# A change to a kernel

A Trainium2 kernel in raw Bass. Each change is traced through the code before it is run; then its result is given, and at the end why.

## The inputs

From the reference program:

~~~python
kernel_name = 'mk_macaron_d1_jaxref_r4_401141'
_drawn_inputs = setup_inputs
def setup_inputs(seed: int=0):
    np.random.seed(seed)
    _w = jnp.asarray
    def _L0_attn_setup():
        import jax, jax.numpy as jnp
        import numpy as np
        B, L, D, H = (2, 512, 256, 16)
        d = D // H
        key = jax.random.key(seed)
        ks = jax.random.split(key, 6)
        X = jax.random.normal(ks[0], (B, L, D), dtype=jnp.float32)
        scale = 0.02
        Wq = scale * jax.random.normal(ks[1], (D, D), dtype=jnp.float32)
        Wk = scale * jax.random.normal(ks[2], (D, D), dtype=jnp.float32)
        Wv = scale * jax.random.normal(ks[3], (D, D), dtype=jnp.float32)
        Wc = scale * jax.random.normal(ks[4], (D, D), dtype=jnp.float32)
        Ltri = scale * jax.random.normal(ks[5], (H, d, d), dtype=jnp.float32)
        return {'X': X, 'Wq': Wq, 'Wk': Wk, 'Wv': Wv, 'Wc': Wc, 'Ltri': Ltri}
    _L0_attn_in = _L0_attn_setup()
    def _L0_ffn_setup():
        import math
        import jax, jax.numpy as jnp
        import numpy as np
        TOP_K = 2
        CAP_FACTOR = 1.25
        CLAMP = 10000.0
        key = jax.random.key(seed)
        k1, k2, k3, k4, k5 = jax.random.split(key, 5)
        B, S, D, F, E = (4, 512, 256, 1024, 8)
        std = 0.02
        return {'x': jax.random.normal(k1, (B, S, D), dtype=jnp.float32), 'Wr': jax.random.normal(k2, (D, E), dtype=jnp.float32) * std, 'W1': jax.random.normal(k3, (E, D, F), dtype=jnp.float32) * std, 'W3': jax.random.normal(k4, (E, D, F), dtype=jnp.float32) * std, 'W2': jax.random.normal(k5, (E, F, D), dtype=jnp.float32) * std}
    _L0_ffn_in = _L0_ffn_setup()
    _d = {'L0_attn_X': _L0_attn_in['X'], 'L0_attn_Wq': _L0_attn_in['Wq'], 'L0_attn_Wk': _L0_attn_in['Wk'], 'L0_attn_Wv': _L0_attn_in['Wv'], 'L0_attn_Wc': _L0_attn_in['Wc'], 'L0_attn_Ltri': _L0_attn_in['Ltri'], 'L0_ffn_Wr': _L0_ffn_in['Wr'], 'L0_ffn_W1': _L0_ffn_in['W1'], 'L0_ffn_W3': _L0_ffn_in['W3'], 'L0_ffn_W2': _L0_ffn_in['W2']}
    _x0 = _d['L0_attn_X']
    _d['L0_attn_X'] = jax.random.normal(jax.random.fold_in(jax.random.key(seed), 1), (4, 2048, 256), dtype=_x0.dtype)
    del _x0
    return _d
def setup_inputs(seed=0):
    import zlib
    import numpy as np
    out = dict(_drawn_inputs(seed))
    spreads = {}
    factors = {'L0_attn_Wq': 3.036,
     'L0_attn_Wk': 2.973,
     'L0_attn_Wv': 3.026,
     'L0_attn_Wc': 2.998,
     'L0_attn_Ltri': 4.086,
     'L0_ffn_Wr': 12.063,
     'L0_ffn_W1': 3.937,
     'L0_ffn_W3': 3.898,
     'L0_ffn_W2': 3.884}
    for name, (base, spread) in spreads.items():
        noise = np.random.default_rng([zlib.crc32(name.encode()), seed]).standard_normal(out[name].shape)
        drawn = base * np.exp(spread * noise) if base else spread * noise
        out[name] = jnp.asarray(drawn.astype(out[name].dtype))
    for name, factor in factors.items():
        out[name] = (out[name] * factor).astype(out[name].dtype)
    return out
~~~

## The kernel

This version passes the check below. Parts that the changes do not touch are left out, as marked.

~~~python
from contextlib import ExitStack
import concourse.bass as bass
from concourse import mybir
F32 = mybir.dt.float32
F32R = mybir.dt.float32r
BF16 = mybir.dt.bfloat16
I32 = mybir.dt.int32
U32 = mybir.dt.uint32
ALU = mybir.AluOpType
ACT = mybir.ActivationFunctionType
AX_X = mybir.AxisListType.X
P = 128
T = 4 * 2048
D = 256
KD = D // P
E = 8
TOPK = 2
F = 1024
KF = F // P
CAP = -(-T * TOPK * 5 // (4 * E))
H = 16
HD = D // H
HH = P // HD
TS = 256
TPE = CAP // TS
MIN_TILES = 2
SLOTS = E * CAP
FJ = KF // 2
WCOLS = KD * 2 * F + KF * D
W2AT = KD * 2 * F
# ... lines 31 to 48 stand in the diff
        return
    eng.wait_ge(sem, value)
def wait_alone(eng, sem, value, passed):
    eng.wait_ge(sem, value)
    eng.sem_inc(passed, 1)
# ... lines 54 to 57 left out
class Memory:
    def __init__(self, nc, ctx, prefix):
        self.nc, self.ctx, self.prefix = nc, ctx, prefix
    def sb(self, name, shape, dt=F32):
        return self.ctx.enter_context(self.nc.sbuf_tensor(self.prefix + name, shape, dt))
    def ps(self, name):
        return self.ctx.enter_context(self.nc.psum_tensor(self.prefix + name, [P, 512], F32))
    def sem(self, name):
        return self.ctx.enter_context(self.nc.semaphore(self.prefix + name))
# ... lines 67 to 79 left out
class Norm:
    def __init__(self, m, name, n):
        self.n = n
        self.stats = m.sb(name + "_stats", [P, n, 6])
        self.mv = m.sb(name + "_mv", [P, n, 2])
        self.var = m.sb(name + "_var", [P, n])
        self.rstd = m.sb(name + "_rstd", [P, n])
        self.seed = m.sb(name + "_seed", [P, n], I32)
        self.shift = m.sb(name + "_shift", [P, n])
    def statistics(self, dve, src, c):
        dve.bn_stats(self.stats[:, c, :], src)
    def deviation(self, dve):
        dve.drain()
        for c in range(self.n):
            dve.bn_aggr(self.mv[:, c, :], self.stats[:, c, :])
        dve.drain()
        dve.tensor_scalar(self.var[:], self.mv[:, :, 1], EPS, None, ALU.add)
        dve.drain()
        inverse_root(dve, self.rstd[:], self.seed[:], self.var[:])
    def moments(self, dve, done):
        self.deviation(dve)
        dve.scalar_tensor_tensor(self.shift[:], self.mv[:, :, 0], -1.0, self.rstd[:], ALU.mult, ALU.mult).then_inc(done, 1)
    def scaled(self, act, src, dst, done):
        for c in range(self.n):
            ins = act.activation(dst[:, c, :], src(c), ACT.Identity, scale=self.rstd[:, c:c + 1],
                                 bias=self.shift[:, c:c + 1])
            if c % 2 == 1:
                ins.then_inc(done, 1)
    def run(self, dve, src, dst, done):
        for c in range(self.n):
            self.statistics(dve, src(c), c)
        self.deviation(dve)
        for c in range(self.n):
            ins = dve.tensor_scalar(dst[:, c, :], src(c), self.mv[:, c, 0:1], self.rstd[:, c:c + 1],
                                    ALU.subtract, ALU.mult)
# ... lines 115 to 122 stand in the diff
            self.xnT = m.sb("r_xnT", [P, KD, n * P])
        self.lg = m.sb("r_lg", [P, n, E])
# ... lines 125 to 132 left out
        self.prob = m.sb("r_prob", [P, n, TOPK])
# ... lines 134 to 136 left out
        self.slot = m.sb("r_slot", [P, n, TOPK], I32)
        self.row = m.sb("r_row", [P, n, TOPK], I32)
# ... lines 139 to 148 stand in the diff
        self.turned = m.sem("r_turned")
# ... lines 150 to 152 left out
        self.exp_ready = m.sem("r_exp_ready")
# ... lines 154 to 163 stand in the diff
        dve.nop().then_inc(self.seen_ready, 1)
    def transposes(self, pe, g, xn):
        for b in range(self.n // 2):
            pe.wait_ge(self.xn_ready, self.n // 2 * g + b + 1)
            if b >= len(self.turn_banks):
                pe.wait_ge(self.xnT_ready, self.n // 2 * g + b + 1 - len(self.turn_banks))
            bank = self.turn_banks[b % len(self.turn_banks)]
            for c in range(2):
                for h in range(KD):
                    at = (h * 2 + c) * P
# ... lines 174 to 224 left out
    def ranks(self, pe, g):
# ... lines 226 to 229 left out
        for c in range(1, n):
            pe.matmul(out[:, c:n, :], self.k.ones[:],
# ... lines 232 to 240 stand in the diff
        dve.tensor_tensor(self.pos[:], self.rank_out(),
                          self.k.region[:].unsqueeze(1).broadcast_to([P, n, E]), ALU.add).then_inc(self.rank_read, 1)
        dve.tensor_reduce(self.more[:], self.chosen[:].rearrange("p c e -> p e c"), AX_X, ALU.add)
        dve.drain()
        dve.tensor_tensor(self.seen[:], self.seen[:], self.more[:], ALU.add).then_inc(self.seen_ready, 1)
        dve.tensor_tensor(self.ohpos[:], self.oh[:], self.pos[:].unsqueeze(2).broadcast_to([P, n, TOPK, E]), ALU.mult)
        dve.wait_ge(self.exp_ready, g + 1)
        dve.tensor_scalar(self.den[:], self.exp[:], 1.0, 1e-12, ALU.add, ALU.add)
        dve.drain()
# ... lines 250 to 257 stand in the diff
        dve.drain()
# ... lines 259 to 281 stand in the diff
        pe.matmul(self.rank_bank[:, self.RANK_AT:self.RANK_AT + E], self.k.ones[:], self.seen[:], start=True, stop=True).then_inc(self.count_made, 1)
# ... lines 283 to 289 stand in the diff
        dve.drain()
        dve.tensor_scalar(cnti, cnti, TS.bit_length() - 1, None, ALU.logical_shift_right)
        dve.drain()
        dve.tensor_scalar(cnt, cnti, float(MIN_TILES), None, ALU.max)
        dve.drain()
        dve.tensor_copy(ntile[:], cnt)
        dve.tensor_tensor_scan(scan, cnt, zero, 0.0, ALU.add, ALU.add)
        dve.memset(first_tile[:, 0:1], 0.0)
        dve.drain()
        dve.tensor_copy(first_tile[:, 1:E + 1], scan)
class Setup:
    def __init__(self, m, k, inputs, bank_b, bank_m):
        self.k, self.inputs, self.pb, self.pm = k, inputs, bank_b, bank_m
        self.raw_qk = m.sb("su_raw_qk", [P, KD, 2 * D])
        self.raw_vr = m.sb("su_raw_vr", [P, KD, WV])
        self.wc_ext = m.sb("su_wc_ext", [P, KD, WV])
        self.wcn = m.sb("su_wcn", [P, KD, D])
        self.lt = m.sb("su_lt", [P, KD, HD])
        self.low = m.sb("su_low", [P, P])
        self.mean = m.sb("su_mean", [P, P])
        self.lbd = m.sb("su_lbd", [P, KD, P])
# ... lines 311 to 316 stand in the diff
        self.wcr_made, self.wcr_ready = m.sem("su_wcr_made"), m.sem("su_wcr_ready")
        self.fold_made = m.sem("su_fold_made")
# ... lines 319 to 332 left out
    def make_masks(self, pool):
# ... lines 334 to 339 left out
        pool.iota(k.expert_i[:], pattern=[[1, E]], base=0, channel_multiplier=0)
        pool.iota(k.region_i[:], pattern=[[CAP, E]], base=0, channel_multiplier=0)
# ... lines 342 to 347 stand in the diff
                           base=0, pattern=[[-1, P]], channel_multiplier=1)
        pool.affine_select(out=k.before[:], in_=k.before[:], compare_op=ALU.is_ge, fill=0.0,
                           base=-1, pattern=[[1, P]], channel_multiplier=-1)
        pool.affine_select(out=k.causal[:], in_=k.causal[:], compare_op=ALU.is_ge, fill=0.0,
                           base=0, pattern=[[1, P]], channel_multiplier=-1)
        pool.affine_select(out=k.heads[:], in_=k.heads[:], compare_op=ALU.is_ge, fill=0.0,
                           base=0, pattern=[[-HD, HH]], channel_multiplier=1).then_inc(masks0, 1)
        pool.wait_ge(masks0, 2)
        pool.affine_select(out=k.heads[:], in_=k.heads[:], compare_op=ALU.is_ge, fill=0.0,
                           base=HD - 1, pattern=[[HD, HH]], channel_multiplier=-1).then_inc(masks0, 1)
        pool.wait_ge(masks0, 3)
        pool.tensor_copy(k.same_head[:].rearrange("p (h e) -> p h e", e=HD),
                         k.heads[:].unsqueeze(2).broadcast_to([P, HH, HD])).then_inc(self.masks, 1)
    def numbers(self, dve):
        k = self.k
# ... lines 363 to 372 stand in the diff
        dve.tensor_tensor(self.low[:], k.causal[:], k.same_head[:], ALU.mult)
        dve.drain()
# ... lines 375 to 424 left out
def load_expert(sp, w, e, raw, raw_loaded, n):
    w1, w3, w2 = w
    pick = (lambda t: t[e]) if isinstance(e, int) else (lambda t: t[bass.ds(e, 1)].rearrange("o a b -> (o a) b"))
    for q in range(PIECES):
        wait(sp, raw_loaded[q % 2], 16 * (PIECES // 2 * n + q // 2))
        if q * PIECE < W2AT:
            kk, col = divmod(q * PIECE, 2 * F)
            src = pick(w1 if col < F else w3)[kk * P:(kk + 1) * P, col % F:col % F + PIECE]
            dst = piece(raw, q)
        else:
            row = (q * PIECE - W2AT) // D * P
            src = pick(w2)[row:row + PIECE // D * P, :].rearrange("(k p) d -> p k d", p=P)
            dst = piece(raw, q).rearrange("p (k d) -> p k d", d=D)
        sp.dma_start(dst, src).then_inc(raw_loaded[q % 2], 16)
def wait_raw(eng, raw_loaded, n, q=None):
    if q is None:
        for b in range(2):
# ... lines 442 to 464 stand in the diff
        def group(t, g):
            return t[g] if isinstance(g, int) else t[bass.ds(g, 1)].rearrange("o p c d -> p (o c) d")
        def rounds(eng, step):
            for s in range(2):
                step(s, s, 0)
            with eng.Fori(1, GR // 2) as i:
                for s in range(2):
                    step(2 * i + s, s, i)
        with nc.Block() as block:
            @block.sync
            def _(sp):
# ... lines 476 to 491 left out
                sp.wait_ge(w_low, 1)
                load_expert(sp, w, 1, raw, raw_loaded, 1)
                wait_raw(sp, raw_loaded, 1)
# ... lines 495 to 507 stand in the diff
                    act.dma_start(group(xn_g, g), xn[s][:]).then_inc(xn_stored[s], 16)
# ... lines 509 to 519 stand in the diff
            @block.vector
# ... lines 521 to 541 stand in the diff
                su.spread_tri(dve)
                step(0, 0, 0)
# ... lines 544 to 547 left out
                step(GR - 2, 0, GR // 2 - 1, last=True)
                step(GR - 1, 1, GR // 2 - 1, last=True)
# ... lines 550 to 570 stand in the diff
                su.column_means(pe)
                step(1, 1, 0)
                su.heads(pe)
                with pe.Fori(1, GR // 2) as i:
                    for s in range(2):
# ... lines 576 to 588 stand in the diff
        y_token = m.sb("y_token", [P, 2], I32)
# ... lines 590 to 596 left out
        ps1 = [m.ps(f"ps1_{b}") for b in range(2)]
# ... lines 598 to 604 stand in the diff
        x_loaded = m.sem("x_loaded")
# ... lines 606 to 629 left out
        def first_of(t):
            return isinstance(t, int)
# ... lines 632 to 639 stand in the diff
                    sp.wait_ge(w_low, PIECES * (e + 2))
                    load_expert(sp, w, e + 2, raw, raw_loaded, e + loaded)
                sp.wait_ge(w_low, PIECES * E)
                load_expert(sp, w, 0, raw, raw_loaded, loaded + E - 2)
                wait_raw(sp, raw_loaded, loaded + E - 2)
            @block.gpsimd
            def _(pool):
                def gather():
                    for sub in range(2):
                        pool.indirect_dma_start(
                            xrow[:, sub, :], None, xn,
                            bass.IndirectOffsetOnAxis(ap=token[:, sub:sub + 1], axis=0),
                            bounds_check=ROWS - 1, oob_is_err=True).then_inc(x_loaded, 16)
                def add():
                    for sub in range(2):
                        pool.indirect_dma_start(
                            acc, bass.IndirectOffsetOnAxis(ap=y_token[:, sub:sub + 1], axis=0),
# ... lines 657 to 665 stand in the diff
                    pool.tensor_copy(y_weight[:], held_weight[:])
                    pool.tensor_copy(y_token[:], held_token[:]).then_inc(y_meta, 1)
# ... lines 668 to 675 stand in the diff
                    wait_alone(pool, y_meta, g + 1, k.passed)
                    hold(at)
                    wait_alone(pool, y_kept, g + 1, k.passed)
# ... lines 679 to 681 left out
                pool.tensor_copy(held_token[:], k.spare[:])
                pool.tensor_copy(y_token[:], k.spare[:]).then_inc(held, 1)
# ... lines 684 to 690 stand in the diff
                gather()
                add_last(n)
                wait_alone(pool, y_meta, n + 1, k.passed)
                wait_alone(pool, y_kept, n + 1, k.passed)
                add()
                wait_alone(pool, y_added, 32 * n + 64, k.passed)
                wait_alone(pool, x_loaded, 32 * n + 32, k.passed)
            @block.tensor
            def _(pe):
                pe.nop().then_inc(x_turned, 1)
                pe.nop().then_inc(y_made, 1)
                def turn(n_loaded):
# ... lines 703 to 777 left out
            def _(dve):
# ... lines 779 to 788 left out
                def tile(e, s, t, g):
                    for j in range(FJ):
# ... lines 791 to 794 left out
                        at = slice(j * 512, (j + 1) * 512)
                        dve.tensor_tensor(h[1][:, at], hid[:, j % 2, :], h[0][:, at].bitcast(F32),
                                          ALU.subtract).then_inc(h_ready, 1)
# ... lines 798 to 801 left out
                    if first_of(t):
                        for q in range(before_y[0], PIECES):
# ... lines 804 to 810 stand in the diff
        x1 = m.sb("x1", [P, 3, MG, D])
# ... lines 812 to 819 left out
        prob = [m.sb(f"prob{b}", [P, 4, 4, P]) for b in range(2)]
# ... lines 821 to 825 left out
        norm1 = [Norm(m, f"n1{b}", MG) for b in range(2)]
# ... lines 827 to 833 stand in the diff
        xt_made = m.sem("xt_made")
# ... lines 835 to 841 left out
        v_kept = m.sem("v_kept")
# ... lines 843 to 850 left out
        xn2_made = m.sem("xn2_made")
# ... lines 852 to 859 stand in the diff
            return (CB - 1) * (n // CB) + n % CB
        with nc.Block() as block:
            @block.sync
            def _(sp):
                def load(g):
                    sp.dma_start(x1[:, g % 3], x1_g[g]).then_inc(x_loaded[g % 3], 16)
                for g in range(3):
                    load(g)
                for g in range(MGS):
# ... lines 869 to 873 left out
                    sp.dma_start(xn_g[g], xn2[:, g % 2]).then_inc(xn2_stored[g % 2], 16)
                for b in range(2):
                    sp.wait_ge(x2_stored[b], 16 * (MGS // 2))
                    sp.wait_ge(xn2_stored[b], 16 * (MGS // 2))
            @block.gpsimd
            def _(pool):
# ... lines 880 to 888 stand in the diff
                    if n % MG == 0:
                        pe.wait_ge(x_loaded[n // MG % 3], 16 * (n // MG // 3 + 1))
                    wait(pe, v_kept, n)
# ... lines 892 to 960 left out
                for n in STEPS:
# ... lines 962 to 966 left out
                    if chunk(n + 2):
# ... lines 968 to 973 stand in the diff
                    if chunk(n + 2):
                        turn_k(n + 2)
# ... lines 976 to 985 stand in the diff
                    act.wait_ge(xt_made, n + 1)
                    act.activation(xT[n % 2][:], xv[:, 0:D].rearrange("p (a t) -> p a t", a=KD),
                                   ACT.Copy).then_inc(xT_ready, 1)
# ... lines 989 to 1013 left out
                def norm_x2(g, c):
# ... lines 1015 to 1017 left out
                    act.activation(xn2[:, g % 2, c, :], x2[:, g % 2, c, :], ACT.Identity,
                                   scale=norm2[g % 2].rstd[:, c:c + 1],
# ... lines 1020 to 1022 left out
                for n in STEPS:
# ... lines 1024 to 1029 stand in the diff
                        keep_q(n + 2)
                    if chunk(n):
# ... lines 1032 to 1040 left out
            def _(dve):
# ... lines 1042 to 1071 left out
                def moments_x1(g):
                    norm1[g % 2].deviation(dve)
                    dve.tensor_tensor(rsq[:, g % 2, :], norm1[g % 2].rstd[:], norm1[g % 2].rstd[:],
                                      ALU.mult).then_inc(n1_ready, 1)
                def stats_x2(n):
# ... lines 1077 to 1083 stand in the diff
                for n in STEPS:
                    g, c = divmod(n, MG)
                    if c == 3 and g >= 1:
                        wait(dve, v_kept, min(n + 3, NCH))
# ... lines 1088 to 1093 stand in the diff
                        norm2[(g - 1) % 2].moments(dve, n2_ready)
# ... lines 1095 to 1101 stand in the diff
                    if c < 4 and 0 <= g < MGS - 1:
                        stats_x1(g + 1, 2 * c)
# ... lines 1104 to 1110 stand in the diff
        self.before = m.sb("before", [P, P], BF16)
        self.ones = m.sb("ones", [P, P], BF16)
        self.causal = m.sb("causal", [P, P])
        self.heads = m.sb("heads", [P, HH])
        self.same_head = m.sb("same_head", [P, P])
        self.expert_i = m.sb("expert_i", [P, E], I32)
        self.region_i = m.sb("region_i", [P, E], I32)
        self.parity_i = m.sb("parity_i", [P, 2], I32)
        self.odd = m.sb("odd", [P, 1])
# ... lines 1120 to 1125 stand in the diff
        self.wr = m.sb("wr", [P, KD, E])
        self.wqk = m.sb("wqk", [P, KD, 2 * D])
        self.wvr = m.sb("wvr", [P, KD, WV])
        self.fold = m.sb("fold", [P, KD, WV])
# ... lines 1130 to 1136 stand in the diff
        k = Constants(m)
# ... lines 1138 to 1152 stand in the diff
    import concourse.bacc as bacc
# ... lines 1154 to 1171 left out
~~~

## The check

Each version is built for the chip and then run in the instruction-level simulator with its race detector on. The run must end, and the outputs must be finite and agree with the reference within bounds. A version can fail by a data race, a semaphore race, a deadlock, NaN or inf, wrong values, a read of memory that it has not written, or a refusal by the build. The simulator fills memory that was never written with NaN and refuses most reads of bytes that still belong to an earlier tile.

## Change 1, to the kernel above

~~~diff
--- before.py
+++ after.py
@@ -31,18 +31,23 @@
 PIECES = 12
 PIECE = WCOLS // PIECES
 NR = 8
+ALONE, SHARED = range(0, 5), range(5, NR)
 GR = T // (NR * P)
 ROWS = T + TS
 SCOLS = SLOTS // P
 EPS = 1e-5
 CLAMP = 10000.0
 DROPPED = 1.0e6
+MIDDLE = T // 2
+VALUES = 3
 RSQRT_SEED = float(0x5F3759DF)
 WV = D + E
 MG = 8
 NCH = T // P
 CB = 2048 // P
 MGS = NCH // MG
+COUNT, TAB = 4, 6
+LAST_ALONE, LAST_SHARED = range(0, 4), range(4, MG)
 PAIR = 2 * HD
 def wait(eng, sem, value):
     if isinstance(value, int) and value <= 0:
@@ -115,8 +120,8 @@
             if c % 2 == 1:
                 ins.then_inc(done, 1)
 class Router:
-    def __init__(self, m, k, n, rank_bank, table, bufs, rank_at=0, turn_banks=None, lg_bank=None):
-        self.k, self.n, self.table = k, n, table
+    def __init__(self, m, k, n, rank_bank, table_bank, shared, at_col, rank_at=0, turn_banks=None, lg_bank=None):
+        self.k, self.n, self.table_bank, self.shared = k, n, table_bank, shared
         self.turn_banks, self.lg_bank, self.rank_bank = turn_banks, lg_bank, rank_bank
         self.RANK_AT = rank_at
         if turn_banks is not None:
@@ -139,10 +144,17 @@
         self.col = m.sb("r_col", [P, n, TOPK], I32)
         self.rank = m.sb("r_rank", [P, n, TOPK])
         self.drop = m.sb("r_drop", [P, n, TOPK])
-        self.at = m.sb("r_at", [P, n, TOPK])
-        self.entry = [m.sb(f"r_entry{b}", [P, n, TOPK, 2]) for b in range(bufs)]
-        self.entry_at = [m.sb(f"r_entry_at{b}", [P, n, TOPK], I32) for b in range(bufs)]
-        self.bufs = bufs
+        self.rowf = [m.sb(f"r_rowf{b}", [P, n, TOPK]) for b in range(2)]
+        self.colf = [m.sb(f"r_colf{b}", [P, n, TOPK]) for b in range(2)]
+        self.half = m.sb("r_half", [P, n, TOPK])
+        self.high = [m.sb(f"r_high{b}", [P, n, TOPK], F32R) for b in range(2)]
+        self.low = [m.sb(f"r_low{b}", [P, n, TOPK]) for b in range(2)]
+        self.picked_row = m.sb("r_picked_row", [P, n, TOPK, P], F32R)
+        self.picked_col = m.sb("r_picked_col", [P, n, TOPK, VALUES, SCOLS], F32R)
+        self.at_col = at_col
+        self.unfilled = m.sb("r_unfilled", [P, SCOLS])
+        self.upper = m.sb("r_upper", [P, SCOLS])
+        self.tokenf = m.sb("r_tokenf", [P, SCOLS])
         self.more = m.sb("r_more", [P, E])
         self.seen = m.sb("r_seen", [P, E], BF16)
         self.xn_ready = m.sem("r_xn_ready")
@@ -154,10 +166,14 @@
         self.chosen_ready = m.sem("r_chosen_ready")
         self.rank_made = m.sem("r_rank_made")
         self.rank_read = m.sem("r_rank_read")
-        self.entry_ready = m.sem("r_entry_ready")
-        self.entered = [m.sem(f"r_entered{b}") for b in range(bufs)]
+        self.placed = m.sem("r_placed")
+        self.picked = m.sem("r_picked")
+        self.col_ready = m.sem("r_col_ready")
+        self.spread_ready = m.sem("r_spread_ready")
+        self.tabled = m.sem("r_tabled")
         self.seen_ready = m.sem("r_seen_ready")
         self.count_made = m.sem("r_count_made")
+        self.count_read = m.sem("r_count_read")
     def start(self, dve):
         dve.memset(self.seen[:], 0.0)
         dve.drain()
@@ -232,9 +248,9 @@
                       self.chosen[:, c - 1:c, :].broadcast_to([P, n - c, E]), start=False, stop=False)
         pe.matmul(out, self.k.ones[:], self.seen[:].unsqueeze(1).broadcast_to([P, n, E]),
                   start=False, stop=True).then_inc(self.rank_made, 1)
-    def place(self, dve, g, b, entered):
+    def place(self, dve, g, b):
         self.place_first(dve, g)
-        self.place_rest(dve, g, b, entered)
+        self.place_rest(dve, b)
     def place_first(self, dve, g):
         n = self.n
         dve.wait_ge(self.rank_made, g + 1)
@@ -250,8 +266,7 @@
         dve.tensor_reduce(self.slotf[:], self.ohpos[:], AX_X, ALU.add)
         dve.reciprocal(self.prob[:, :, 0], self.den[:])
         dve.drain()
-    def place_rest(self, dve, g, b, entered):
-        n, entry, entry_at = self.n, self.entry[b], self.entry_at[b]
+    def place_rest(self, dve, b):
         dve.tensor_copy(self.slot[:], self.slotf[:])
         dve.scalar_tensor_tensor(self.rank[:], self.idx[:], -float(CAP), self.slotf[:], ALU.mult, ALU.add)
         dve.tensor_tensor(self.prob[:, :, 1], self.exp[:], self.prob[:, :, 0], ALU.mult)
@@ -259,23 +274,73 @@
         dve.tensor_scalar(self.row[:], self.slot[:], P - 1, None, ALU.bitwise_and)
         dve.tensor_scalar(self.col[:], self.slot[:], P.bit_length() - 1, None, ALU.logical_shift_right)
         dve.tensor_scalar(self.drop[:], self.rank[:], float(CAP), DROPPED, ALU.is_ge, ALU.mult)
-        dve.drain()
-        dve.scalar_tensor_tensor(self.at[:], self.row[:], float(SCOLS), self.col[:], ALU.mult, ALU.add)
-        wait(dve, self.entered[b], entered)
-        token = self.k.token[:].rearrange("p (g c) -> p g c", c=n)
-        token = token[:, g] if isinstance(g, int) else token[:, bass.ds(g, 1)].rearrange("p o c -> p (o c)")
-        dve.tensor_copy(entry[:, :, :, 0].bitcast(I32), token.unsqueeze(2).broadcast_to([P, n, TOPK]))
-        dve.tensor_scalar(entry[:, :, :, 1], self.prob[:], 0.5, None, ALU.mult)
-        dve.drain()
-        dve.tensor_tensor(entry_at[:], self.at[:], self.drop[:], ALU.add).then_inc(self.entry_ready, 1)
-    def enter(self, pool, g, b):
-        wait_alone(pool, self.entry_ready, g + 1, self.k.passed)
-        for c in range(self.n):
+        dve.tensor_scalar(self.half[:], self.prob[:], 0.5, None, ALU.mult)
+        dve.drain()
+        dve.tensor_copy(self.rowf[b][:], self.row[:])
+        dve.tensor_tensor(self.colf[b][:], self.col[:], self.drop[:], ALU.add)
+        dve.tensor_copy(self.high[b][:], self.half[:])
+        dve.drain()
+        dve.tensor_tensor(self.low[b][:], self.half[:], self.high[b][:].bitcast(F32),
+                          ALU.subtract).then_inc(self.placed, 1)
+    def mark_of(self, g, c):
+        mark = self.k.mark[:].rearrange("p (g c) -> p g c", c=self.n)
+        return mark[:, g, c:c + 1] if isinstance(g, int) else mark[:, bass.ds(g, 1), c:c + 1].rearrange("p o c -> p (o c)")
+    def scalars(self, g, b, c, j):
+        return self.mark_of(g, c), self.high[b][:, c, j:j + 1].bitcast(F32), self.low[b][:, c, j:j + 1]
+    def pick(self, pool, g, b, chunks):
+        k = self.k
+        pool.wait_ge(self.placed, g + 1)
+        wait(pool, self.tabled, g)
+        for c in chunks:
             for j in range(TOPK):
-                pool.indirect_dma_start(
-                    self.table, bass.IndirectOffsetOnAxis(ap=self.entry_at[b][:, c, j:j + 1], axis=0),
-                    self.entry[b][:, c, j, :], None,
-                    bounds_check=SLOTS - 1, oob_is_err=False).then_inc(self.entered[b], 16)
+                pool.tensor_scalar(self.picked_row[:, c, j, :], k.steps[:, 0:P], self.rowf[b][:, c, j:j + 1], None,
+                                   ALU.is_equal)
+                for v, scalar in enumerate(self.scalars(g, b, c, j)):
+                    ins = pool.tensor_scalar(self.picked_col[:, c, j, v, :], k.steps[:], self.colf[b][:, c, j:j + 1],
+                                             scalar, ALU.is_equal, ALU.mult)
+        ins.then_inc(self.picked, 1)
+    def pick_rows(self, dve, g, b):
+        k = self.k
+        dve.drain()
+        wait(dve, self.tabled, g)
+        for i, c in enumerate(self.shared):
+            for j in range(TOPK):
+                dve.tensor_scalar(self.at_col[:, i, j, :], k.steps[:], self.colf[b][:, c, j:j + 1], None, ALU.is_equal)
+                ins = dve.tensor_scalar(self.picked_row[:, c, j, :], k.steps[:, 0:P], self.rowf[b][:, c, j:j + 1], None,
+                                        ALU.is_equal)
+            ins.then_inc(self.col_ready, 1)
+    def spread(self, act, g, b, ready):
+        act.wait_ge(self.placed, g + 1)
+        for i, c in enumerate(self.shared):
+            act.wait_ge(self.col_ready, ready + i + 1)
+            for j in range(TOPK):
+                for v, scalar in enumerate(self.scalars(g, b, c, j)):
+                    ins = act.activation(self.picked_col[:, c, j, v, :], self.at_col[:, i, j, :], ACT.Copy, scale=scalar)
+            ins.then_inc(self.spread_ready, 1)
+    def tabulate(self, pe, g, first, last, shared=None):
+        n, out = self.n, self.table_bank[:, 0:VALUES * SCOLS]
+        pe.wait_ge(self.picked, g + 1)
+        if shared is not None:
+            pe.wait_ge(self.spread_ready, shared)
+        for c in range(n):
+            for j in range(TOPK):
+                ins = pe.matmul(out, self.picked_row[:, c, j, :], self.picked_col[:, c, j].rearrange("p v s -> p (v s)"),
+                                start=(first and c == 0 and j == 0), stop=(last and c == n - 1 and j == TOPK - 1))
+        ins.then_inc(self.tabled, 1)
+    def read_table(self, dve, src, token, weight):
+        marks = src[:, 0:SCOLS]
+        dve.tensor_scalar(self.unfilled[:], marks, 0.0, None, ALU.is_equal)
+        dve.tensor_scalar(self.upper[:], marks, 0.0, None, ALU.is_gt)
+        dve.tensor_copy(self.tokenf[:], src[:, SCOLS:2 * SCOLS])
+        dve.drain()
+        dve.tensor_tensor(weight[:], src[:, 2 * SCOLS:3 * SCOLS], self.tokenf[:], ALU.add)
+        dve.drain()
+        dve.scalar_tensor_tensor(self.tokenf[:], marks, float(MIDDLE), self.upper[:], ALU.add, ALU.subtract)
+        dve.tensor_tensor(self.unfilled[:].rearrange("p (n s) -> p n s", s=TS // P),
+                          self.unfilled[:].rearrange("p (n s) -> p n s", s=TS // P),
+                          self.k.sparef[:].unsqueeze(1).broadcast_to([P, SCOLS * P // TS, TS // P]), ALU.mult)
+        dve.drain()
+        dve.tensor_tensor(token[:], self.tokenf[:], self.unfilled[:], ALU.add)
     def count(self, pe, groups):
         pe.wait_ge(self.seen_ready, groups + 1)
         pe.wait_ge(self.rank_read, groups)
@@ -283,7 +348,8 @@
     def tiles(self, dve, ntile, first_tile):
         cnt, cnti, scan, zero = self.lg[:, 0, :], self.topi[:, 0, :].bitcast(I32), self.lg[:, 1, :], self.lg[:, 2, :]
         dve.wait_ge(self.count_made, 1)
-        dve.tensor_scalar(cnt, self.rank_bank[:, self.RANK_AT:self.RANK_AT + E], float(CAP), float(TS - 1), ALU.min, ALU.add)
+        dve.tensor_scalar(cnt, self.rank_bank[:, self.RANK_AT:self.RANK_AT + E], float(CAP), float(TS - 1), ALU.min,
+                          ALU.add).then_inc(self.count_read, 1)
         dve.memset(zero, 0.0)
         dve.drain()
         dve.tensor_copy(cnti, cnt)
@@ -311,6 +377,7 @@
         self.bbd = m.sb("su_bbd", [P, KD, P])
         self.wr_loaded, self.loads = m.sem("su_wr_loaded"), m.sem("su_loads")
         self.masks0, self.masks = m.sem("su_masks0"), m.sem("su_masks")
+        self.marks = m.sem("su_marks")
         self.means_made, self.centered = m.sem("su_means_made"), m.sem("su_centered")
         self.tri_ready = m.sem("su_tri_ready")
         self.bbd_made, self.bbd_ready = m.sem("su_bbd_made"), m.sem("su_bbd_ready")
@@ -342,6 +409,7 @@
         pool.iota(k.parity_i[:], pattern=[[1, 2]], base=0, channel_multiplier=1)
         pool.iota(k.token[:], pattern=[[P, T // P]], base=0, channel_multiplier=1)
         pool.iota(k.spare[:], pattern=[[P, TS // P]], base=T, channel_multiplier=1)
+        pool.iota(k.steps_i[:], pattern=[[1, SCOLS]], base=0, channel_multiplier=0)
         pool.memset(k.ones[:], 1.0).then_inc(masks0, 1)
         pool.wait_ge(masks0, 1)
         pool.affine_select(out=k.ident[:], in_=k.ident[:], compare_op=ALU.not_equal, fill=1.0,
@@ -363,10 +431,16 @@
         dve.wait_ge(self.masks0, 1)
         dve.tensor_copy(k.expert[:], k.expert_i[:])
         dve.tensor_copy(k.region[:], k.region_i[:])
+        dve.tensor_copy(k.steps[:], k.steps_i[:])
+        dve.tensor_scalar(k.mark[:], k.token[:], float(-MIDDLE), None, ALU.add)
+        dve.tensor_scalar(k.sparef[:], k.spare[:], float(-MIDDLE), None, ALU.add)
         dve.tensor_scalar(k.parity_i[:], k.parity_i[:], HD, None, ALU.bitwise_and)
         dve.drain()
+        dve.tensor_scalar(k.mark_up[:], k.mark[:], 0.0, None, ALU.is_ge)
         dve.tensor_scalar(k.odd[:], k.parity_i[:, 0:1], 0.5, None, ALU.is_gt)
         dve.tensor_scalar(k.even[:], k.parity_i[:, 0:1], 0.5, None, ALU.is_lt)
+        dve.drain()
+        dve.tensor_tensor(k.mark[:], k.mark[:], k.mark_up[:], ALU.add).then_inc(self.marks, 1)
     def spread_tri(self, dve):
         k = self.k
         dve.wait_ge(self.masks, 1)
@@ -442,23 +516,24 @@
             eng.wait_ge(raw_loaded[b], 16 * (PIECES // 2) * (n + 1))
     else:
         eng.wait_ge(raw_loaded[q % 2], 16 * (PIECES // 2 * n + q // 2 + 1))
-def route_phase(nc, k, attention, x_in, xn_out, x1_out, out, tables, w, slot_a, raw, raw_loaded, tiles_out):
+def route_phase(nc, k, attention, x_in, xn_out, x1_out, out, entries, w, slot_a, raw, raw_loaded, tiles_out):
     ntile, first_tile = tiles_out
     with ExitStack() as ctx:
         m = Memory(nc, ctx, "r1_")
         xin = [m.sb(f"xin{s}", [P, NR, D]) for s in range(2)]
         xn = [m.sb(f"xn{s}", [P, NR, D]) for s in range(2)]
         zeros = m.sb("zeros", [P, D])
-        unfilled = m.sb("unfilled", [P, SCOLS, 2])
-        turn_banks = [m.ps(f"turn{i}") for i in range(4)]
-        r = Router(m, k, NR, m.ps("rank"), tables[0], 2, turn_banks=turn_banks, lg_bank=m.ps("lg"))
-        norm = Norm(m, "n", NR)
+        turn_banks = [m.ps(f"turn{i}") for i in range(3)]
+        r = Router(m, k, NR, m.ps("rank"), m.ps("table"), SHARED,
+                   m.sb("at_col", [P, len(SHARED), TOPK, SCOLS]), turn_banks=turn_banks, lg_bank=m.ps("lg"))
+        norm = [Norm(m, f"n{s}", NR) for s in range(2)]
         su = Setup(m, k, attention, m.ps("pb"), m.ps("pm"))
         x_loaded = [m.sem(f"x_loaded{s}") for s in range(2)]
         x_copied = [m.sem(f"x_copied{s}") for s in range(2)]
         xn_stored = [m.sem(f"xn_stored{s}") for s in range(2)]
         w_high = m.sem("w_high")
         w_low = m.sem("w_low")
+        n_ready = m.sem("n_ready")
         blank = m.sem("blank")
         cleared = m.sem("cleared")
         x_g, x1_g, xn_g = (t[0:T, :].rearrange("(g c p) d -> g p c d", p=P, c=NR) for t in (x_in, x1_out, xn_out))
@@ -495,13 +570,14 @@
             @block.scalar
             def _(act):
                 act.wait_ge(blank, 1)
-                for i in range(2):
-                    act.dma_start(tables[i].rearrange("(p n) c -> p (n c)", p=P),
-                                  unfilled[:].rearrange("p n c -> p (n c)")).then_inc(cleared, 16)
                 for t in (xn_out, x1_out, out):
                     act.dma_start(t[T:ROWS, :].rearrange("(r p) d -> p r d", p=P),
                                   zeros[:].unsqueeze(1).broadcast_to([P, TS // P, D])).then_inc(cleared, 16)
-                def step(g, s, i):
+                def ln(g, s, i):
+                    act.wait_ge(n_ready, g + 1)
+                    wait(act, xn_stored[s], 16 * i)
+                    norm[s].scaled(act, lambda c: xin[s][:, c, :], xn[s], r.xn_ready)
+                def step(g, s, i, last=False):
                     act.wait_ge(x_loaded[s], 16 * i + 16)
                     act.dma_start(group(x1_g, g), xin[s][:]).then_inc(x_copied[s], 16)
                     r.keep_xnT(act, g)
@@ -509,11 +585,22 @@
                     r.weigh(act, g)
                     if isinstance(g, int) and g == 1:
                         su.keep_heads(act)
-                rounds(act, step)
+                    r.spread(act, g, s, len(SHARED) * g)
+                    if not last:
+                        ln(g + 2, s, i + 1)
+                ln(0, 0, 0)
+                ln(1, 1, 0)
+                step(0, 0, 0)
+                step(1, 1, 0)
+                with act.Fori(1, GR // 2 - 1) as i:
+                    for s in range(2):
+                        step(2 * i + s, s, i)
+                step(GR - 2, 0, GR // 2 - 1, last=True)
+                step(GR - 1, 1, GR // 2 - 1, last=True)
                 su.keep_fold(act)
                 wait_raw(act, raw_loaded, 0)
                 act.activation(slot_a[0][:], raw[:], ACT.Copy).then_inc(w_high, 1)
-                act.wait_ge(cleared, 16 * 5)
+                act.wait_ge(cleared, 16 * 3)
                 for s in range(2):
                     act.wait_ge(x_copied[s], 16 * (GR // 2))
                     act.wait_ge(xn_stored[s], 16 * (GR // 2))
@@ -521,21 +608,19 @@
             def _(dve):
                 def ln(g, s, i):
                     dve.wait_ge(x_loaded[s], 16 * (i + 1))
-                    wait(dve, xn_stored[s], 16 * i)
-                    norm.run(dve, lambda c: xin[s][:, c, :], xn[s], r.xn_ready)
+                    for c in range(NR):
+                        norm[s].statistics(dve, xin[s][:, c, :], c)
+                    norm[s].moments(dve, n_ready)
                 def step(g, s, i, last=False):
                     r.choose(dve, g)
-                    r.place(dve, g, s, 16 * NR * TOPK * i)
+                    r.place(dve, g, s)
+                    r.pick_rows(dve, g, s)
                     if not last:
                         ln(g + 2, s, i + 1)
                     if isinstance(g, int) and g == 0:
                         su.center(dve)
                 su.numbers(dve)
-                dve.memset(zeros[:], 0.0)
-                dve.memset(unfilled[:], 0.0)
-                dve.drain()
-                dve.tensor_copy(unfilled[:].rearrange("p (n s) c -> p n s c", s=TS // P)[:, :, :, 0].bitcast(I32),
-                                k.spare[:].unsqueeze(1).broadcast_to([P, SCOLS * P // TS, TS // P])).then_inc(blank, 1)
+                dve.memset(zeros[:], 0.0).then_inc(blank, 1)
                 r.start(dve)
                 ln(0, 0, 0)
                 ln(1, 1, 0)
@@ -550,21 +635,27 @@
                 dve.wait_ge(w_high, 1)
                 dve.tensor_tensor(slot_a[1][:], raw[:], slot_a[0][:].bitcast(F32), ALU.subtract).then_inc(w_low, 1)
                 r.tiles(dve, ntile, first_tile)
+                dve.wait_ge(r.tabled, GR)
+                r.read_table(dve, r.table_bank, *entries)
             @block.gpsimd
             def _(pool):
                 su.make_masks(pool)
-                pool.wait_ge(cleared, 16 * 5)
-                rounds(pool, lambda g, s, i: r.enter(pool, g, s))
-                for s in range(2):
-                    pool.wait_ge(r.entered[s], 16 * NR * TOPK * (GR // 2))
+                pool.wait_ge(su.marks, 1)
+                for g in range(GR):
+                    r.pick(pool, g, g % 2, ALONE)
             @block.tensor
             def _(pe):
+                def table(g):
+                    known = isinstance(g, int)
+                    r.tabulate(pe, g, known and g == 0, known and g == GR - 1, len(SHARED) * (g + 1))
                 def step(g, s, i):
                     r.transposes(pe, g, xn[s])
                     wait(pe, r.chosen_ready, g)
                     r.logits(pe, g)
                     wait(pe, r.rank_read, g)
                     r.ranks(pe, g)
+                    if not (isinstance(g, int) and g == 0):
+                        table(g - 1)
                 pe.wait_ge(su.masks, 1)
                 pe.wait_ge(su.wr_loaded, 16)
                 step(0, 0, 0)
@@ -576,13 +667,14 @@
                         step(2 * i + s, s, i)
                 su.fold_heads(pe)
                 r.count(pe, GR)
-def expert_phase(nc, k, name, xn, acc, table, w, slot_a, raw, raw_loaded, tiles, loaded):
+                table(GR - 1)
+def expert_phase(nc, k, name, xn, acc, entries, w, slot_a, raw, raw_loaded, tiles, loaded):
     ntile, first_tile = tiles
     with ExitStack() as ctx:
         m = Memory(nc, ctx, name)
         slot_b = [m.sb("wb_hi", [P, WCOLS], F32R), m.sb("wb_lo", [P, WCOLS], F32R)]
         slots = [slot_a, slot_b]
-        entries = m.sb("entries", [P, E * TPE, TS // P, 2])
+        slot_token, slot_weight = (t[:].rearrange("p (n s) -> p n s", s=TS // P) for t in entries)
         token = m.sb("token", [P, 2], I32)
         held_token = m.sb("held_token", [P, 2], I32)
         held_weight = m.sb("held_weight", [P, 2])
@@ -598,7 +690,6 @@
         ps3 = [m.ps(f"ps3_{b}") for b in range(2)]
         psx = m.ps("psx")
         psy = m.ctx.enter_context(nc.psum_tensor(name + "psy", [P, 2, 512], F32))
-        entries_loaded = m.sem("entries_loaded")
         token_ready = m.sem("token_ready")
         held = m.sem("held")
         y_meta = m.sem("y_meta")
@@ -632,8 +723,6 @@
         with nc.Block() as block:
             @block.sync
             def _(sp):
-                sp.dma_start(entries[:].rearrange("p n s c -> p (n s c)"),
-                             table.rearrange("(p n) c -> p (n c)", p=P)).then_inc(entries_loaded, 16)
                 if loaded > 2:
                     load_expert(sp, w, 1, raw, raw_loaded, loaded - 1)
                 with sp.Fori(0, E - 2) as e:
@@ -657,9 +746,8 @@
                             yrow[:, sub, :], None, bounds_check=ROWS - 1, oob_is_err=True,
                             compute_op=ALU.add).then_inc(y_added, 16)
                 def hold(at):
-                    pool.tensor_copy(held_weight[:], entries[:, at, :, 1].rearrange("p o s -> p (o s)"))
-                    pool.tensor_copy(held_token[:], entries[:, at, :, 0].rearrange("p o s -> p (o s)").bitcast(I32)
-                                     ).then_inc(held, 1)
+                    pool.tensor_copy(held_weight[:], slot_weight[:, at, :].rearrange("p o s -> p (o s)"))
+                    pool.tensor_copy(held_token[:], slot_token[:, at, :].rearrange("p o s -> p (o s)")).then_inc(held, 1)
                 def add_last(g):
                     pool.wait_ge(y_added, 32 * g + 32)
                     wait_alone(pool, held, g + 1, k.passed)
@@ -668,8 +756,7 @@
                 def tile(e, s, t, g):
                     at = bass.ds(e * TPE + t, 1)
                     wait_alone(pool, x_turned, g + 1, k.passed)
-                    pool.tensor_copy(token[:], entries[:, at, :, 0].rearrange("p o s -> p (o s)").bitcast(I32)
-                                     ).then_inc(token_ready, 1)
+                    pool.tensor_copy(token[:], slot_token[:, at, :].rearrange("p o s -> p (o s)")).then_inc(token_ready, 1)
                     wait_alone(pool, token_ready, g + 1, k.passed)
                     gather()
                     add_last(g)
@@ -684,7 +771,6 @@
                 pool.nop().then_inc(y_kept, 1)
                 wait_alone(pool, held, 1, k.passed)
                 add()
-                pool.wait_ge(entries_loaded, 16)
                 experts(pool, tile)
                 n = total(pool)
                 wait_alone(pool, x_turned, n + 1, k.passed)
@@ -804,7 +890,7 @@
                             low_w(e, s, q)
                 low_x(1)
                 experts(dve, tile)
-def middle_phase(nc, k, x1_in, xn_out, x2_out, table, tiles_out):
+def middle_phase(nc, k, x1_in, xn_out, x2_out, entries, tiles_out):
     ntile, first_tile = tiles_out
     with ExitStack() as ctx:
         m = Memory(nc, ctx, "mi_")
@@ -827,7 +913,10 @@
         norm2 = [Norm(m, f"n2{b}", MG) for b in range(2)]
         sc = m.ctx.enter_context(nc.psum_tensor("mi_sc", [P, 4, 512], F32))
         qk, xv, kv, yo = m.ps("qk"), m.ps("xv"), m.ps("kv"), m.ps("yo")
-        r = Router(m, k, MG, xv, table, 2, rank_at=WV)
+        at_col = prob[0][:].rearrange("p i h t -> p (i h t)")[:, 0:len(LAST_SHARED) * TOPK * SCOLS]
+        r = Router(m, k, MG, xv, xv, LAST_SHARED,
+                   at_col.rearrange("p (c j s) -> p c j s", j=TOPK, s=SCOLS), rank_at=WV)
+        tab = m.sb("tab", [P, VALUES * SCOLS])
         x_loaded = [m.sem(f"x_loaded{b}") for b in range(3)]
         n1_ready = m.sem("n1_ready")
         n2_ready = m.sem("n2_ready")
@@ -852,8 +941,9 @@
         x2_stored = [m.sem(f"x2_stored{b}") for b in range(2)]
         xn2_stored = [m.sem(f"xn2_stored{b}") for b in range(2)]
         vzero = m.sem("vzero")
+        tab_kept = m.sem("tab_kept")
         x1_g, x2_g, xn_g = (t[0:T, :].rearrange("(g c p) d -> g p c d", p=P, c=MG) for t in (x1_in, x2_out, xn_out))
-        STEPS = range(-2, NCH + 5)
+        STEPS = range(-2, NCH + TAB + 1)
         def chunk(n):
             return 0 <= n < NCH
         def states(n):
@@ -880,9 +970,7 @@
                 for b in range(3):
                     pool.memset(vpad[b][:], 0.0).then_inc(vzero, 1)
                 for g in range(MGS):
-                    r.enter(pool, g, g % 2)
-                for b in range(2):
-                    pool.wait_ge(r.entered[b], 16 * MG * TOPK * (MGS // 2))
+                    r.pick(pool, g, g % 2, range(MG) if g < MGS - 1 else LAST_ALONE)
             @block.tensor
             def _(pe):
                 def turn_x(n):
@@ -968,6 +1056,11 @@
                         project_v(n + 2)
                     if chunk(n + 1):
                         scores(n + 1)
+                    if c == TAB and g >= 1:
+                        wait(pe, v_kept, min(n + 3, NCH))
+                        if g == MGS:
+                            pe.wait_ge(r.count_read, 1)
+                        r.tabulate(pe, g - 1, True, True, len(LAST_SHARED) if g == MGS else None)
                     if chunk(n):
                         attend(n)
                         update(n)
@@ -976,10 +1069,13 @@
                     if chunk(n + 3):
                         if c == 3 and g >= 1:
                             pe.wait_ge(r.rank_read, g)
+                        if c == TAB and g >= 1:
+                            pe.wait_ge(tab_kept, g)
                         turn_x(n + 3)
                     if chunk(n):
                         project_out(n)
-                r.count(pe, MGS)
+                    if n == NCH + COUNT:
+                        r.count(pe, MGS)
             @block.scalar
             def _(act):
                 def keep_x(n):
@@ -1024,6 +1120,8 @@
                     g, c = divmod(n, MG)
                     if c == 2 and g >= 1:
                         r.weigh(act, g - 1)
+                    if c == 4 and g == MGS:
+                        r.spread(act, MGS - 1, (MGS - 1) % 2, 0)
                     if chunk(n + 2):
                         keep_k(n + 2)
                         keep_v(n + 2)
@@ -1077,7 +1175,11 @@
                     g, c = divmod(n, MG)
                     dve.wait_ge(x2_ready, n + 1)
                     norm2[g % 2].statistics(dve, x2[:, g % 2, c, :], c)
+                def keep_table(g):
+                    dve.wait_ge(r.tabled, g + 1)
+                    dve.tensor_tensor(tab[:], tab[:], xv[:, 0:VALUES * SCOLS], ALU.add).then_inc(tab_kept, 1)
                 r.start(dve)
+                dve.memset(tab[:], 0.0)
                 for c in range(MG):
                     stats_x1(0, c)
                 moments_x1(0)
@@ -1088,6 +1190,10 @@
                         r.place_first(dve, g - 1)
                     if chunk(n + 1):
                         mask(n + 1)
+                    if n == NCH + COUNT:
+                        r.tiles(dve, ntile, first_tile)
+                    if c == TAB and g >= 1:
+                        keep_table(g - 1)
                     if chunk(n):
                         keep_state(n)
                     if c == 0 and g >= 1:
@@ -1095,7 +1201,9 @@
                     if c == 1 and g >= 1:
                         r.choose_scaled(dve, lgs[:, (g - 1) % 2], norm2[(g - 1) % 2].rstd[:])
                     if c == 3 and g >= 1:
-                        r.place_rest(dve, g - 1, (g - 1) % 2, 16 * MG * TOPK * ((g - 1) // 2))
+                        r.place_rest(dve, (g - 1) % 2)
+                    if c == 3 and g == MGS:
+                        r.pick_rows(dve, MGS - 1, (MGS - 1) % 2)
                     if chunk(n):
                         add_out(n)
                         stats_x2(n)
@@ -1104,7 +1212,8 @@
                         stats_x1(g + 1, 2 * c + 1)
                     if c == 4 and 0 <= g < MGS - 1:
                         moments_x1(g + 1)
-                r.tiles(dve, ntile, first_tile)
+                dve.drain()
+                r.read_table(dve, tab, *entries)
 class Constants:
     def __init__(self, m):
         self.ident = m.sb("ident", [P, P])
@@ -1120,6 +1229,11 @@
         self.even = m.sb("even", [P, 1])
         self.token = m.sb("token", [P, T // P], I32)
         self.spare = m.sb("spare", [P, TS // P], I32)
+        self.steps_i = m.sb("steps_i", [P, SCOLS], I32)
+        self.steps = m.sb("steps", [P, SCOLS])
+        self.mark = m.sb("mark", [P, T // P])
+        self.mark_up = m.sb("mark_up", [P, T // P])
+        self.sparef = m.sb("sparef", [P, TS // P])
         self.expert = m.sb("expert", [P, E])
         self.region = m.sb("region", [P, E])
         self.passed = m.sem("passed")
@@ -1130,7 +1244,6 @@
 def macaron(nc, x, wqT, wkT, wvT, wcT, wc, ltriT, wr, w1, w3, w2, out):
     xn = nc.dram_tensor("normed_rows", (ROWS, D), F32).ap()
     x1 = nc.dram_tensor("x1", (ROWS, D), F32).ap()
-    tables = [nc.dram_tensor(f"table{i}", (SLOTS, 2), F32).ap() for i in range(2)]
     weights = (w1, w3, w2)
     with ExitStack() as ctx:
         m = Memory(nc, ctx, "c_")
@@ -1138,15 +1251,16 @@
         slot_a = [m.sb("wa_hi", [P, WCOLS], F32R), m.sb("wa_lo", [P, WCOLS], F32R)]
         raw_loaded = [m.sem(f"raw_loaded{b}") for b in range(2)]
         tiles = [(m.sb(f"ntile{i}", [P, E], I32), m.sb(f"first{i}", [P, E + 1], I32)) for i in range(2)]
+        entries = (m.sb("slot_token", [P, SCOLS], I32), m.sb("slot_weight", [P, SCOLS]))
         attention = dict(wqT=wqT, wkT=wkT, wvT=wvT, wcT=wcT, wc=wc, ltriT=ltriT, wr=wr)
         with ExitStack() as early:
             raw = early.enter_context(nc.sbuf_tensor("raw1", [P, WCOLS], F32))
-            route_phase(nc, k, attention, x, xn, x1, out, tables, weights, slot_a, raw, raw_loaded, tiles[0])
-            expert_phase(nc, k, "e1_", xn, x1, tables[0], weights, slot_a, raw, raw_loaded, tiles[0], 2)
-        middle_phase(nc, k, x1, xn, out, tables[1], tiles[1])
+            route_phase(nc, k, attention, x, xn, x1, out, entries, weights, slot_a, raw, raw_loaded, tiles[0])
+            expert_phase(nc, k, "e1_", xn, x1, entries, weights, slot_a, raw, raw_loaded, tiles[0], 2)
+        middle_phase(nc, k, x1, xn, out, entries, tiles[1])
         with ExitStack() as late:
             raw = late.enter_context(nc.sbuf_tensor("raw2", [P, WCOLS], F32))
-            expert_phase(nc, k, "e2_", xn, out, tables[1], weights, slot_a, raw, raw_loaded, tiles[1], 2 + E)
+            expert_phase(nc, k, "e2_", xn, out, entries, weights, slot_a, raw, raw_loaded, tiles[1], 2 + E)
 def kernel(L0_attn_X, L0_attn_Wq, L0_attn_Wk, L0_attn_Wv, L0_attn_Wc, L0_attn_Ltri,
            L0_ffn_Wr, L0_ffn_W1, L0_ffn_W3, L0_ffn_W2):
     import numpy as np
~~~

### Trace

1. The hunks in order.
   - Constants ALONE/SHARED, MIDDLE=4096, VALUES=3, COUNT=4, TAB=6, LAST_*.
   - Router takes a PSUM table bank and `at_col`; gains double-buffered `rowf/colf/high/low`, `picked_row`, `picked_col`; semaphores `placed, picked, col_ready, spread_ready, tabled, count_read`.
   - `place_rest` yields row/col floats and a split weight instead of scatter entries.
   - `pick`, `pick_rows`, `spread`, `tabulate`, `read_table` replace the indirect DMA table.
   - `tiles` increments `count_read`; Setup adds `marks`, iota `steps_i`, mark constants.
   - Route phase: three turn banks plus a `table` bank, two Norms, normalisation moved to ACT, `cleared` 3 DMAs.
   - Expert phase: entries come from SBUF.
   - Middle phase: table in bank `xv`, `tab` accumulator, STEPS up to 70, count at n=68.
   - `macaron`: SBUF `entries`, DRAM tables removed.

2. Sizes. CAP=2560, SLOTS=20480, SCOLS=160, so the table is 3*160=480 fp32 columns, inside one 512-column bank. Route banks: 3 turn + rank + table + lg + pb + pm = 8, which equals the PSUM limit the Trainium skill gives. The largest new SBUF is `picked_col` 8*2*3*160*4=30720 B and `picked_row` 8192 B; `at_col` is 3840 B in route and aliases `prob[0]` (2048 floats, 1280 used) in middle. The whole total cannot be formed from the printed lines.

3. Do the values decode? `mark` = token-4096, plus 1 where it is >= 0, so it lies in -4096..-1 or 1..4096; zero means unfilled. Decode: `marks + MIDDLE - upper` gives the token. An unfilled slot gives 4096 + (spare-4096) = spare. Token 4096 has mark 1, decoded 1+4096-1=4096. Odd marks reach 4095, 12 significant bits, which the F32R copy must hold; the skill does not state F32R's width, and the centring at MIDDLE keeps the need low. Weight is `high` plus `low`, both summed in `read_table`. A dropped entry has colf above 1e6 and matches no step. Row = slot&127 becomes the output partition and col = slot>>7 the column, the same slot layout as the old `row*SCOLS+col`.

4. Is each drain in `place_rest` in place? `prob[:, :, 1]` is followed by the old drain, then `half`, a drain, `high`, a drain, and `low` with `placed`. In `read_table`, `tokenf` is read by the weight add, then a drain, then rewritten. Each instruction has at most one PSUM tensor input. Closed.

5. Route, double buffers. Does `place_rest(g+2)` overwrite `rowf[b]` while the pool still picks g? DVE runs `pick_rows(g+1)` first, with `wait(dve, self.tabled, g+1)`; `tabled` reaches g+1 after table(g), which waited `picked >= g+1` and `spread_ready >= 3(g+1)`. For g=0: picked 1, spread_ready 3. For g=4: 5 and 15. The single `at_col`, `picked_row` and `picked_col` close through the same wait; the pool has `wait(pool, self.tabled, g)`, and ACT's writes come after `col_ready`, which DVE raises after its own wait.

6. Route, deadlock. PE step 1 runs transposes(1), logits, ranks, table(0). Table(0) needs ACT spread(0), after weigh(0), and DVE `pick_rows(0)`, needing only ranks(0). ACT then runs ln(2), needing `n_ready` 3 from DVE ln(2), which follows `pick_rows(0)` and a load. keep_xnT(1) follows. PE waiting for keep_xnT(1) holds neither. Last: PE runs table(6) in step 7, then fold_heads, count, table(7); ACT has finished spread(7) before `keep_fold`; DVE waits `tabled` 8 last. No cycle. ACT trips: 0, 1, Fori i=1,2 (g=2..5), 6, 7; eight groups, with ln issued for 0..7.

7. Normalisation on ACT. `scaled` raises `xn_ready` on odd c, 4 per group, as transposes expects. Overwriting `xn[s]` for g+2 waits `xn_stored[s]` at 16*(i+1), and PE's reads are covered because keep_xnT(g) precedes on ACT. The `xn` store comes after keep_xnT(g), itself behind PE work that waited all of `xn_ready`. Norm s is rewritten only after choose(g), downstream of ACT's scaled(g). With three turn banks, b=3 waits `xnT_ready` 4g+1; the next group's bank 0 follows logits(g), whose waits and keep_xnT's bank index are left out. `cleared` is 3 DMAs, 48, which matches.

8. Table accumulation in route: start only for int g=0, c=0, j=0; stop only for g=7. Nothing else touches that bank, so by the skill's `first_mm` rule its partial sums survive eight groups.

9. Middle, bank `xv`. At c=6, PE waits `v_kept >= n+3`, so chunk n+2 has left the bank; rank columns were read at c=3, waited before turn_x. Tabulate writes 0:480; turn_x(n+3) waits `tab_kept >= g`. First n=14: tabulate(0), tab_kept 1. At n=62 there is no turn_x; the next writer is ranks(7), behind `chosen_ready` from DVE, issued after keep_table(6). At n=68 count writes and tiles reads; at n=70 tabulate(7) waits `count_read` 1. ACT's reads of `xv` before tabulate end at `v_kept`; keep_x comes after turn_x. So no two engines meet on the bank.

10. Middle, last group. Pool picks chunks 0..3 after tabled 7 (n=62); DVE pick_rows 4..7 at n=67, ACT spread at n=68 with ready 0, PE at n=70 waits picked 8 and spread_ready 4. `prob[0]` was last read by attend(62), ahead of ranks(7), whose `rank_made` DVE waited in place_first at n=67. STEPS ends at 70, so it reaches keep_table(7). What the hidden lines do at c=5 and 6 with g=8 is left out.

11. Operand legality. Pool touches only SBUF. Its two pointer scalars are F32 both, the same dtype. ACT Copy takes a [P,1] scale, F32 through bitcast; in route `mark_of` gives it a register offset, a form for which the Trainium skill does not say anything against or for. Steps and marks reach the pool through `su.marks`, raised by DVE's last write in `numbers`; `steps_i` is written before the `masks0` increment. `tab` is set by memset before its first add, with many DVE instructions and drains between.

12. Expert phase: `slot_token` and `slot_weight` are fully written by `read_table` on all 160 columns, in the preceding block. The removed `entries_loaded` wait had guarded only the removed load.

13. Weighing: every suspicion traced closes. The riskiest new access is tabulate's write of the shared `xv` bank, closed by `wait(pe, v_kept, min(n + 3, NCH))` before and `pe.wait_ge(tab_kept, g)` after. Remaining doubt lies in SBUF space, the register-addressed scalar and unseen lines. The forecast is a pass.

Verdict before the run: it passes the check (chance of passing: 80 in 100).

### Result

The version passed the check. It also gave the right result on a Trainium2 chip.

## Why change 1 passed

A near version failed with a data race:

~~~text
RaceCondition: Single-core race (core 0)
READ(mi_tab) without proper synchronization with prior op WRITE(mi_tab) which is DVE instruction #2648, but this READ is only synchronized with DVE instructions through #2646.
Prior Instruction I-11327 : DVE TensorTensor wait:S[mi_r_tabled]>=8 out=[dt.float32@mi_tab_set:[[480, 128], [1, 480]]] in=[dt.float32@mi_tab_set:[[480, 128], [1, 480]], dt.float32@mi_xv_set:[[512, 128], [1, 480]]] op=AluOpType.add  update:S[mi_tab_kept]++1
[cut]
~~~

From that version to this one:

~~~diff
--- before.py
+++ after.py
@@ -1213,4 +1213,5 @@
                     if c == 4 and 0 <= g < MGS - 1:
                         moments_x1(g + 1)
+                dve.drain()
                 r.read_table(dve, tab, *entries)
 class Constants:
~~~

The weakest place is the end of the middle phase. `tab` collects the table through `keep_table`, and its last addition comes in the final step: `STEPS` ends at n=70, where g=8 and c=6, so `keep_table(7)` runs. The printed lines put no DVE compute between that `tensor_tensor` and `r.read_table(dve, tab, *entries)`, whose first two instructions read `tab[:, 0:160]` and the third columns 160 to 319. The only semaphore that the addition raises, `tab_kept`, is waited on by PE, not by DVE. `dve.drain()` is what orders the last addition before the reads.

The near version lacks exactly that line. Its message names the pair: a TensorTensor write of `mi_tab`, DVE instruction #2648, waiting on `S[mi_r_tabled]>=8`, which is `keep_table(7)`; the read is synchronized only through #2646.

The rule comes from the message and agrees with the Trainium skill: VectorE's own per-instruction flush does not make a same-engine read-after-write safe, while an explicit drain waits for the engine to go idle. How the near version behaves on the chip is not shown; for a tile that the previous instruction wrote, the skill measured a stale tail, and here the first read takes the early columns.

In the route phase, `dve.wait_ge(r.tabled, GR)` orders the reads after PE's writes.

The trace in hindsight. The forecast was right, but the decisive line was never examined. Step 4 checked drains only inside `place_rest` and `read_table`; step 11 covered `tab` from memset to its first addition, not from its last addition to `read_table`; step 13 chose the `xv` bank as the riskiest access. One clause of step 6 is too narrow: `pick_rows(0)` does not need only ranks(0), since `place_first` ahead of it also has `dve.wait_ge(self.exp_ready, g + 1)`; the finding of no cycle stands. Steps 7 and 10 named left-out lines (the `logits` waits, the `keep_xnT` bank index, the c=5 and c=6 work at g=8), and step 3 left F32R's width open. The pass settles those doubts for this input, together with the space total and the register-addressed scalar of steps 2 and 11: the version built, matched the reference and was right on the chip.

To carry over. When a change adds an SBUF accumulator updated by VectorE in a loop and read by VectorE right after it, trace the last update to the first read and look for a drain or a wait there, not only for the waits that face other engines.
